# Layer 0 dense/scatter split moved from column 1000 to 1150, with window zones shrunk from five units to one and the slot schedule recosted

A Trainium2 kernel in raw Bass, reviewed for correctness before it was run.

## The reference

~~~python
import numpy as np
import jax
import jax.numpy as jnp
def _softmax(x, axis=-1):
    return jax.nn.softmax(x, axis=axis)
def _gelu(x):
    return jax.nn.gelu(x, approximate=True)
def _silu(x):
    return jax.nn.silu(x)
def _sigmoid(x):
    return jax.nn.sigmoid(x)
def _layernorm(x, axis=-1, eps=1e-05):
    m = jnp.mean(x, axis=axis, keepdims=True)
    v = jnp.var(x, axis=axis, keepdims=True)
    return (x - m) / jnp.sqrt(v + eps)
def _scatter_add(tgt, idx, src, axis=0):
    return tgt.at[idx].add(src)
def _segment_sum(src, seg, n):
    return jax.ops.segment_sum(src, seg, n)
kernel_name = 'mk_gnn_resnorm_d4_gnn_r16_92e58b'
def setup_inputs(seed: int=0):
    np.random.seed(seed)
    _w = jnp.asarray
    def _rec_inputs():
        import jax
        import jax.numpy as jnp
        _gk = jax.random.key(seed)
        x = 0.0002542 + 0.9999 * jax.random.normal(jax.random.fold_in(_gk, 1), (12500, 64), jnp.float32)
        src = jax.random.randint(jax.random.fold_in(_gk, 2), (400000,), 0, 12500, jnp.int32)
        dst = jnp.minimum((12500 * jax.random.uniform(jax.random.fold_in(_gk, 3), (400000,)) ** 2.0).astype(jnp.int32), 199999)
        _o = jnp.argsort(dst, stable=True)
        src = src[_o]
        dst = dst[_o]
        edge_type_2 = jax.random.randint(jax.random.fold_in(_gk, 13), (400000,), 0, 2, jnp.int32)
        edge_weight = jax.random.uniform(jax.random.fold_in(_gk, 14), (400000,), jnp.float32, 0.0, 0.999999)
        edge_weight_n2 = jax.random.uniform(jax.random.fold_in(_gk, 15), (400000,), jnp.float32, 0.0, 0.999999)
        return (x, src, dst, edge_type_2, edge_weight, edge_weight_n2)
    x, src, dst, edge_type_2, edge_weight, edge_weight_n2 = _rec_inputs()
    def _L0_gnn_setup():
        import jax, jax.numpy as jnp
        import numpy as np
        N_ENTITIES = 12500
        N_RELATIONS = 2
        EMBED_DIM = 64
        N_EDGES = 125000
        key = jax.random.key(seed)
        k1, k2, k3, k4, k5, k6, k7, k8 = jax.random.split(key, 8)
        edge_index = jax.random.randint(k1, (2, N_EDGES), 0, N_ENTITIES, dtype=jnp.int32)
        edge_type = jax.random.randint(k2, (N_EDGES,), 0, N_RELATIONS, dtype=jnp.int32)
        entity_emb = jax.random.normal(k3, (N_ENTITIES, EMBED_DIM), dtype=jnp.float32)
        relation_emb = jax.random.normal(k4, (N_RELATIONS, EMBED_DIM), dtype=jnp.float32)
        att_w = jax.random.normal(k5, (2 * EMBED_DIM, 1), dtype=jnp.float32) * 0.08
        att_b = jax.random.normal(k6, (1,), dtype=jnp.float32) * 0.08
        W_w = jax.random.normal(k7, (EMBED_DIM, EMBED_DIM), dtype=jnp.float32) * 0.12
        W_b = jax.random.normal(k8, (EMBED_DIM,), dtype=jnp.float32) * 0.12
        return {'edge_index': edge_index, 'edge_type': edge_type, 'entity_emb': entity_emb, 'relation_emb': relation_emb, 'att_w': att_w, 'att_b': att_b, 'W_w': W_w, 'W_b': W_b}
    _L0_gnn_all = _L0_gnn_setup()
    _L0_gnn_in = {k: v for k, v in _L0_gnn_all.items() if k in ('relation_emb', 'att_w', 'att_b', 'W_w', 'W_b')}
    del _L0_gnn_all
    def _L1_gnn_setup():
        import jax, jax.numpy as jnp
        import numpy as np
        N_NODES = 6250
        N_EDGES = 100000
        IN_FEATS = 64
        OUT_FEATS = 64
        key = jax.random.key(seed)
        k_x, k_src, k_dst, k_w = jax.random.split(key, 4)
        x = jax.random.normal(k_x, (N_NODES, IN_FEATS), dtype=jnp.float32)
        src = jax.random.randint(k_src, (N_EDGES,), 0, N_NODES, dtype=jnp.int64)
        dst = jax.random.randint(k_dst, (N_EDGES,), 0, N_NODES, dtype=jnp.int64)
        bound = 1.0 / np.sqrt(IN_FEATS)
        W = jax.random.uniform(k_w, (OUT_FEATS, IN_FEATS), dtype=jnp.float32, minval=-bound, maxval=bound)
        b = jnp.zeros((OUT_FEATS,), dtype=jnp.float32)
        return {'x': x, 'src': src, 'dst': dst, 'W': W, 'b': b}
    _L1_gnn_all = _L1_gnn_setup()
    _L1_gnn_in = {k: v for k, v in _L1_gnn_all.items() if k in ('W', 'b')}
    del _L1_gnn_all
    def _L2_gnn_setup():
        import jax, jax.numpy as jnp
        import numpy as np
        N_NODES = 3125
        N_EDGES = 100000
        N_FEAT = 64
        key = jax.random.key(seed)
        k1, k2, k3 = jax.random.split(key, 3)
        x = jax.random.normal(k1, (N_NODES, N_FEAT), dtype=jnp.float32)
        edge_index = jax.random.randint(k2, (2, N_EDGES), 0, N_NODES, dtype=jnp.int64)
        edge_weights = jax.random.uniform(k3, (N_EDGES,), dtype=jnp.float32)
        return {'x': x, 'edge_index': edge_index, 'edge_weights': edge_weights}
    _L2_gnn_all = _L2_gnn_setup()
    _L2_gnn_in = {k: v for k, v in _L2_gnn_all.items() if k in ()}
    del _L2_gnn_all
    def _L3_gnn_setup():
        import jax, jax.numpy as jnp
        import numpy as np
        N_NODES = 6250
        N_EDGES = 100000
        D_FEAT = 64
        key = jax.random.key(seed)
        k1, k2, k3, k4 = jax.random.split(key, 4)
        inputs = jax.random.normal(k1, (N_NODES, D_FEAT), dtype=jnp.float32)
        eidx = jax.random.randint(k2, (2, N_EDGES), 0, N_NODES, dtype=jnp.int32)
        enorm = jax.random.uniform(k3, (N_EDGES,), dtype=jnp.float32)
        esgn = jax.random.normal(k4, (N_EDGES,), dtype=jnp.float32)
        return {'inputs': inputs, 'eidx': eidx, 'enorm': enorm, 'esgn': esgn}
    _L3_gnn_all = _L3_gnn_setup()
    _L3_gnn_in = {k: v for k, v in _L3_gnn_all.items() if k in ()}
    del _L3_gnn_all
    return {'x': x, 'src': src, 'dst': dst, 'edge_type_2': edge_type_2, 'edge_weight': edge_weight, 'edge_weight_n2': edge_weight_n2, 'L0_gnn_relation_emb': _L0_gnn_in['relation_emb'], 'L0_gnn_att_w': _L0_gnn_in['att_w'], 'L0_gnn_att_b': _L0_gnn_in['att_b'], 'L0_gnn_W_w': _L0_gnn_in['W_w'], 'L0_gnn_W_b': _L0_gnn_in['W_b'], 'L1_gnn_W': _L1_gnn_in['W'], 'L1_gnn_b': _L1_gnn_in['b']}
def reference(x, src, dst, edge_type_2, edge_weight, edge_weight_n2, L0_gnn_relation_emb, L0_gnn_att_w, L0_gnn_att_b, L0_gnn_W_w, L0_gnn_W_b, L1_gnn_W, L1_gnn_b):
    import jax
    import jax.numpy as jnp
    def _L0_gnn_ref(edge_index, edge_type, entity_emb, relation_emb, att_w, att_b, W_w, W_b):
        import jax, jax.numpy as jnp
        import numpy as np
        N_ENTITIES = 12500
        N_RELATIONS = 2
        EMBED_DIM = 64
        N_EDGES = 125000
        head = entity_emb[edge_index[0]]
        tail = entity_emb[edge_index[1]]
        rel = relation_emb[edge_type]
        head_rel = jnp.concatenate([head, rel], axis=-1)
        att_scores = jax.nn.sigmoid(head_rel @ att_w + att_b)
        neighbor_emb = att_scores * tail
        aggr_emb = jax.ops.segment_sum(neighbor_emb, edge_index[0], num_segments=N_ENTITIES)
        return jnp.tanh(aggr_emb @ W_w.T + W_b)
    def _L1_gnn_ref(x, src, dst, W, b):
        import jax, jax.numpy as jnp
        import numpy as np
        N_NODES = 6250
        N_EDGES = 100000
        IN_FEATS = 64
        OUT_FEATS = 64
        n = x.shape[0]
        agg = jax.ops.segment_sum(x[src], dst, num_segments=n)
        deg = jax.ops.segment_sum(jnp.ones(src.shape, x.dtype), dst, num_segments=n)
        h = jnp.where(deg[:, None] > 0, agg, x)
        return h @ W.T + b
    def _L2_gnn_ref(x, edge_index, edge_weights):
        import jax, jax.numpy as jnp
        import numpy as np
        N_NODES = 3125
        N_EDGES = 100000
        N_FEAT = 64
        src = edge_index[0]
        tgt = edge_index[1]
        messages = x[src] * edge_weights[:, None]
        out = jax.ops.segment_sum(messages, tgt, num_segments=x.shape[0])
        return out
    def _L3_gnn_ref(inputs, eidx, enorm, esgn):
        import jax, jax.numpy as jnp
        import numpy as np
        N_NODES = 6250
        N_EDGES = 100000
        D_FEAT = 64
        sidx, tidx = (eidx[0], eidx[1])
        message = inputs[sidx] * (esgn * enorm)[:, None]
        res = jax.ops.segment_sum(message, tidx, num_segments=inputs.shape[0])
        return res
    edge_index = jnp.stack([src, dst])
    x = _layernorm(x + _L0_gnn_ref(edge_index, edge_type_2, x, L0_gnn_relation_emb, L0_gnn_att_w, L0_gnn_att_b, L0_gnn_W_w, L0_gnn_W_b), axis=-1)
    x = _layernorm(x + _L1_gnn_ref(x, src, dst, L1_gnn_W, L1_gnn_b), axis=-1)
    x = _layernorm(x + _L2_gnn_ref(x, edge_index, edge_weight), axis=-1)
    x = _layernorm(x + _L3_gnn_ref(x, edge_index, edge_weight, edge_weight_n2), axis=-1)
    return x
_drawn_inputs = setup_inputs
def setup_inputs(seed=0):
    import zlib
    import numpy as np
    out = dict(_drawn_inputs(seed))
    spreads = {'L1_gnn_b': (0.0, 0.1)}
    factors = {}
    for name, (base, spread) in spreads.items():
        noise = np.random.default_rng([zlib.crc32(name.encode()), seed]).standard_normal(out[name].shape)
        drawn = base * np.exp(spread * noise) if base else spread * noise
        out[name] = jnp.asarray(drawn.astype(out[name].dtype))
    for name, factor in factors.items():
        out[name] = (out[name] * factor).astype(out[name].dtype)
    return out
~~~

## The kernel before

This version passed the check below.

Parts that the change does not touch are left out, as marked.

~~~python
import concourse.bass as bass
from concourse import mybir
from concourse.alu_op_type import AluOpType as ALU
from contextlib import ExitStack
F32, I32, I16, BF16 = mybir.dt.float32, mybir.dt.int32, mybir.dt.int16, mybir.dt.bfloat16
ACT = mybir.ActivationFunctionType
AX = mybir.AxisListType
ds = bass.ds
P = 128
N, F, E = 12500, 64, 400000
C = E // P
GC = 5
NG = C // GC
Q = 125
CQ = C // Q
HQ = CQ // GC
GE = GC * P
T = (N + P - 1) // P
NP = T * P
LAST = N - (T - 1) * P
BT_ = 7
NB = T // BT_
BN = BT_ * P
KEYS = 2 * NP
ROWS = KEYS + P
EPS = 1e-5
NTAB = 3
XW = F + 1
CD = 1350
NT = (C - CD) // GC
G0 = CD // GC
D = 5
DT = D * T
WD = 64
WC = 94
FAR = 65536.0
NOWHERE = 1048576.0
R = 6
OHR = 3
BR = 10
PSD = 4
FZ = 14
C0 = 1000
G00 = C0 // GC
NT0 = NG - G00
MSGS = 2
IDXS = 4
UZ = 5
PARTS = [(0, 200, (5,), 4), (200, 300, (3, 2), 4), (300, 500, (2, 2, 1), 4), (500, 700, (1, 1, 1, 1, 1), 3),
         (700, 1050, (1, 1, 1, 1, 1), 4), (1050, CD, (1, 1, 1, 1, 1), D)]
BLOCKS = [(g + sum(parts[:i]), k) for a, b, parts, _ in PARTS for g in range(a, b, GC) for i, k in enumerate(parts)]
NBLK = len(BLOCKS)
BLOCK_OF = [b for b, (_, k) in enumerate(BLOCKS) for _ in range(k)]
def rows_of(c):
    return next((d for _, b, _, d in PARTS if c < b), WD)
ROWS_OF = [rows_of(c) for c, _ in BLOCKS]
NB0 = BLOCK_OF[C0 - 1] + 1
def segments(blocks_n, width, slack):
    first, base = [], None
    for b in range(blocks_n):
        at = N * (BLOCKS[b][0] / C) ** 2
        if base is None or at - base > width - D - slack:
            first.append(b)
            base = at
    return first + [blocks_n], [s for s, (a, z) in enumerate(zip(first, first[1:] + [blocks_n])) for _ in range(a, z)]
SEGS, SEG_OF = segments(NBLK, WC, 4)
NSEG = len(SEGS) - 1
SEGS0, SEG_OF0 = segments(NB0, WD, 6)
NS0 = len(SEGS0) - 1
def slots(seg_of, block_cost, zone_cost, zones_per, slots_n, first):
    blocks_n, segs_n = len(seg_of), seg_of[-1] + 1
    per = (sum(block_cost) + segs_n * zones_per * zone_cost) / (slots_n - 6 - first)
    blocks, zones = [0], [0]
    b = z = 0
    spent = 0.0
    for n in range(slots_n):
        due = per * (n + 1 - first)
        while spent < due and z < segs_n * zones_per and b and z < zones_per * (seg_of[b - 1] + 1) and \
                (b == blocks_n or seg_of[b] != seg_of[b - 1]) and b == blocks[-1]:
            z += 1
            spent += zone_cost
        while spent < due and b < blocks_n and (b == 0 or seg_of[b] == seg_of[b - 1] or
                                                (z == zones_per * seg_of[b] and b == blocks[-1])):
            b += 1
            spent += block_cost[b - 1]
        blocks.append(b)
        zones.append(z)
    assert b == blocks_n and z == segs_n * zones_per
    return blocks, zones
def trailing_slots(block_cost, zone_cost):
    work = []
    for s_ in range(NSEG + 1):
        blocks = list(range(SEGS[s_], SEGS[s_ + 1])) if s_ < NSEG else []
        zones = [(max(len(blocks) // 5, 2) + z * len(blocks) * 7 // (10 * FZ), z) for z in range(FZ if s_ else 0)]
        for i, b in enumerate(blocks):
            work += [(zone_cost, False) for at, _ in zones if at == i] + [(block_cost[b], True)]
        work += [(zone_cost, False) for at, _ in zones if at >= len(blocks)]
    per = sum(cost for cost, _ in work) / (NT - 6)
    blocks, zones = [0], [0]
    i, spent = 0, 0.0
    for n in range(NT):
        b, z = blocks[-1], zones[-1]
        while i < len(work) and spent < per * (n + 1):
            cost, is_block = work[i]
            if not is_block and z % FZ == 0 and zones[-1] < z:
                break
            spent, i, b, z = spent + cost, i + 1, b + is_block, z + (not is_block)
        blocks.append(b)
        zones.append(z)
    assert blocks[-1] == NBLK and zones[-1] == NSEG * FZ
    for s_ in range(2, NSEG):
        freed = next(n for n in range(NT) if zones[n + 1] >= (s_ - 1) * FZ)
        assert freed < next(n for n in range(NT) if blocks[n + 1] > SEGS[s_])
    return blocks, zones
BLOCK_END, ZONE_END = trailing_slots(
    [max(0.17 * k * d, 0.12 * k * d + 0.14 * d + 0.2) for (_, k), d in zip(BLOCKS, ROWS_OF)], 1.5)
QD, QT = 170, 45
NQD, NQT = -(-CD // QD), -(-NT // QT)
def lists_in(per_layer, l, q):
    n = [2, 3, 3]
    return 16 * (sum(n[k] * len(range(q % 2, per_layer, 2)) for k in range(l)) + n[l] * (q // 2 + 1))
NU = -(-T // 4)
BLOCK0_END, ZONE0_END = slots(SEG_OF0, [0.13 * k * d + 0.24 * d for (_, k), d in zip(BLOCKS[:NB0], ROWS_OF)],
                              11.0, NU // UZ, NT0, 8)
def gathered(l, n):
    per_layer = (NT - n % R + R - 1) // R
    return (l * per_layer + n // R + 1) * 16 * GC
def padded(n):
    return -(-n // 8) * 8
ND, ND0, NTT = padded(NBLK), padded(NB0), padded(NT)
NCB = CD - C0
XB_AT = [min(n for n in range(NT0) if BLOCK0_END[n + 1] > SEGS0[s_]) for s_ in range(NS0)]
def landed(n):
    return [16 * (1 + len(range(k, n, NTAB))) for k in range(NTAB)]
def xw_loads(n):
    return 16 * sum(GC if G00 + m < G0 else 1 for m in range(n % 2, n + 1, 2))
SLICES = [(0, 32), (32, 64), (64, 84), (84, T)]
ZONES = [(z * T // FZ, (z + 1) * T // FZ) for z in range(FZ)]
def program(nc, x, src, dst, edge_type_2, edge_weight, edge_weight_n2, rel, att_w, att_b, W0, b0, W1, b1, out):
    ctx = ExitStack()
    with ctx:
        def sb(name, shape, dt=F32):
            return ctx.enter_context(nc.sbuf_tensor(name, shape, dt))
        def sem(name):
            return ctx.enter_context(nc.semaphore(name))
        tables = [nc.dram_tensor(f"table{k}", (ROWS, F), F32, kind="Internal").ap() for k in range(NTAB)]
        xt = [nc.dram_tensor(f"xt{l}", (NP, F), F32, kind="Internal").ap() for l in range(3)]
        key_rows = nc.dram_tensor("key_rows", (NG, GE), I16, kind="Internal").ap()
        cmin_d = nc.dram_tensor("cmin_d", (1, C), I32, kind="Internal").ap()
        base_d = nc.dram_tensor("base_d", (1, C), F32, kind="Internal").ap()
        bad_d = nc.dram_tensor("bad_d", (E,), F32, kind="Internal").ap()
        nbad_d = nc.dram_tensor("nbad_d", (1, 4 * NG), I32, kind="Internal").ap()
        nq_d = nc.dram_tensor("nq_d", (1, Q), F32, kind="Internal").ap()
        src_d, dst_d = (nc.dram_tensor(f"{n}_d", (P, C), F32, kind="Internal").ap() for n in ("src", "dst"))
        w_d = nc.dram_tensor("w_d", (2, P, C), F32, kind="Internal").ap()
        AR = 11700
        mem = sb("mem", [P, AR + 2 * CQ * P + 4 * C])
        big = mem[:, AR:AR + 2 * CQ * P + 2 * C]
        src_i, dst_l = (mem[:, AR + 2 * CQ * P + k * C:AR + 2 * CQ * P + (k + 1) * C] for k in (2, 3))
        src_i = src_i.bitcast(I32)
        y = big[:, 0:2 * CQ * P]
        w1_c, w12_c = (big[:, 2 * CQ * P + k * C:2 * CQ * P + (k + 1) * C] for k in range(2))
        dinfo = sb("dinfo", [1, ND + ND0 + NTT + 64 + 32 + padded(NCB)], I16)
        xs = sb("xs", [P, T * XW])
        acc = sb("acc", [P, NP])
        arena = mem[:, 0:AR]
        key_f = arena[:, 0:C]
        same = arena[:, 3125:3765].bitcast(BF16)
        oh = arena[:, 3765:4085].bitcast(BF16)
        keyb = arena[:, 4085:4725].bitcast(I16)
        bts = arena[0:WD, 4725:4725 + GE]
        msg = arena[:, 5365:5365 + MSGS * GC * F]
        blk0 = arena[:, 6005:6005 + BR * DT // 2].bitcast(BF16)
        lo0 = arena[:, 8455:8455 + BR * P].bitcast(BF16)
        at_sb = [arena[:, 9735 + p * 512:9735 + (p + 1) * 512] for p in range(2)]
        xb = [arena[:, 10759 + p * P:10759 + (p + 1) * P] for p in range(2)]
        xw = [arena[0:WD, 11015 + p * GC * F:11015 + (p + 1) * GC * F] for p in range(2)]
        iota_i = arena[:, 9735:9735 + DT].bitcast(I32)
        zeros = arena[:, 8455:8455 + ROWS * F // P // 16]
        tsum = arena[:, 2910:2910 + BN]
        zb = arena[:, 4702:4702 + BT_ * F]
        hb = arena[:, 5150:5150 + BT_ * F]
        GW = GC * XW
        gbuf = arena[:, 0:R * GW]
        OW = GC * WD
        ohr = arena[:, 1950:1950 + OHR * OW]
        blk = arena[:, 2910:2910 + BR * DT]
        los = arena[:, 7810:7810 + BR * P]
        lo_d = arena[:, 9090:9090 + GC * P]
        own = [arena[:, 3806 + p * BT_ * F:3806 + (p + 1) * BT_ * F] for p in range(2)]
        squares = [[arena[:, 5598 + p * BT_ * F:5598 + (p + 1) * BT_ * F] for p in range(2)]] + \
                  [[arena[:, 4702 + p * BT_ * F:4702 + (p + 1) * BT_ * F] for p in range(2)]] * 3
        zT = [arena[0:F, 3806:3806 + BN], arena[0:F, 2910:2910 + BN]]
        badg = arena[0:1, 2910:2910 + 4 * NG].bitcast(I32)
        fix_oh = los[:, 0:P]
        fkey = arena[:, 5500:5500 + P // 2].bitcast(I16)
        fkcol = arena[:, 5564:5565].bitcast(I16)[:, 0:1]
        fkf = arena[:, 5565:5566]
        fsame = arena[:, 5600:5600 + P]
        frow = arena[:, 5728:5728 + F]
        fmsg = arena[:, 5792:5792 + F]
        fcol = sb("fcol", [P, 2], I32)
        fbad = sb("fbad", [P, 1])
        fdst = sb("fdst", [P, 1])
        fw = sb("fw", [P, 1])
        tot_i = sb("tot_i", [1, 4], I32)
        zero_c = sb("zero_c", [P, 1])
        rep = sb("rep", [P, GC])
        trash = sb("trash", [P, GC])
        idx = sb("idx", [P, IDXS * GC], I32)
        rep7 = sb("rep7", [P, BT_])
        iota_f = sb("iota_f", [P, P])
        iota2 = sb("iota2", [P, 2 * P])
        ident = sb("ident", [P, P])
        lower = sb("lower", [P, P], BF16)
        trash_i = sb("trash_i", [P, 1], I32)
        trash_f = sb("trash_f", [P, 1])
        w_in = sb("w_in", [F, 2 * F])
        w0T = sb("w0T", [F, F])
        w1T = sb("w1T", [F + 1, F + 1])
        bias = sb("bias", [P, 2 * F])
        attw = sb("attw", [P, 2 * F])
        relb = sb("relb", [P, 2 * F])
        attb = sb("attb", [P, 1])
        relc = sb("relc", [P, 2])
        att = sb("att", [P, 2 * T])
        zatt = sb("zatt", [P, T])
        stat = sb("stat", [P, 3 * T])
        cmin = sb("cmin", [Q, CQ], I32)
        base_q = sb("base_q", [Q, CQ])
        nb_q = sb("nb_q", [Q, HQ])
        nq = sb("nq", [Q, 1])
        nb_i = sb("nb_i", [Q, HQ * 4], I32)
        wlim = sb("wlim", [Q, 1])
        epsc = sb("epsc", [P, 1])
        raw = [acc[0:Q, k * CQ * P:(k + 1) * CQ * P] for k in range(3)] + \
              [y[0:Q, k * CQ * P:(k + 1) * CQ * P] for k in range(2)]
        r_dst, r_src, r_key, r_w, r_w2 = raw
        key16 = acc[0:Q, 3 * CQ * P:3 * CQ * P + CQ * P // 2].bitcast(I16)
        cm_i = w1_c[0:1, :].bitcast(I32)
        cm_f = w12_c[0:1, :]
        brow = w1_c[0:1, :]
        bmin, segb, boff = (arena[0:1, 3125 + k * ND:3125 + k * ND + NBLK] for k in range(3))
        rows0 = 3125 + 3 * ND
        segb0, boff0 = (arena[0:1, rows0 + k * ND0:rows0 + k * ND0 + NB0] for k in range(2))
        gmin = arena[0:1, rows0 + 2 * ND0:rows0 + 2 * ND0 + NT]
        rows1 = rows0 + 2 * ND0 + NTT
        sbase, sbase0 = arena[0:1, rows1:rows1 + NSEG], arena[0:1, rows1 + 64:rows1 + 64 + NS0]
        nq_row = stat[0:1, 0:Q]
        offs_i, offs0_i, cols_i, bases_i, bases0_i, cbase_i = (
            dinfo[:, sum(m[:k]):sum(m[:k + 1])] for m in [(ND, ND0, NTT, 64, 32, padded(NCB))] for k in range(6))
        si = y[:, 0:CD].bitcast(I32)
        badr = r_src
        kd = dst_l[:, 0:CD]
        nslo = src_i[:, 0:CD].bitcast(F32)
        nkt = key_f[:, 0:C0]
        DENSE_AT = 9730
        dense = [mem[:, DENSE_AT + p * WC * T:DENSE_AT + (p + 1) * WC * T] for p in range(2)]
        LISTS_AT = DENSE_AT + 2 * WC * T
        kd_q, nslo_q, wd_q, src_q, dst_q, wt_q = ([mem[:, at + p * n:at + (p + 1) * n] for p in range(2)] for n, at in (
            [(QD, LISTS_AT + 2 * k * QD) for k in range(3)] + [(QT * GC, LISTS_AT + 6 * QD + 2 * k * QT * GC) for k in range(3)]))
        assert LISTS_AT + 6 * (QD + QT * GC) <= AR + 2 * CQ * P + 4 * C
        win = big[:, 0:2 * WD * T]
        stage = [big[:, 2 * CQ * P + p * NTAB * BN:2 * CQ * P + (p + 1) * NTAB * BN] for p in range(2)]
        ps = ctx.enter_context(nc.psum_tensor("ps", [P, 4096], F32))
        BK = 512
        ps_bt = ps[0:WD, 0:GE]
        ps_m = ps[:, 2 * BK:2 * BK + GC * F]
        ps_pair = [ps[:, (3 + 2 * p) * BK:(5 + 2 * p) * BK] for p in range(2)]
        ps_tr0 = [ps[:, (3 + p) * BK:(4 + p) * BK] for p in range(2)]
        ps_s = [ps[:, (5 + p) * BK:(6 + p) * BK] for p in range(2)]
        ps_d = [ps[:, k * BK:k * BK + DT] for k in (0, 1, 2, 6)]
        ps_w = [ps[:, (3 + p) * BK:(3 + p) * BK + WD] for p in range(2)]
        ps_f = ps[:, 5 * BK:5 * BK + WC]
        ps_x = ps[:, 5 * BK + 2 * P:5 * BK + 3 * P]
        iota_p = ps[:, 7 * BK:7 * BK + DT]
        ps_T = ps[0:F, 0:BN]
        ps_B = [ps[:, (2 + p) * BK:(2 + p) * BK + BT_ * F] for p in range(2)]
        ps_O = [ps[:, (6 - p) * BK:(6 - p) * BK + BT_ * (F + 1)] for p in range(2)]
        const_done, ld_dst, ld_st, ld_w, ld_c, ld_x, xpad = (sem(n) for n in (
            "const_done", "ld_dst", "ld_st", "ld_w", "ld_c", "ld_x", "xpad"))
        key16_done, keyrow_w, list_done, tr_done, dch, zeros_done = (sem(n) for n in (
            "key16_done", "keyrow_w", "list_done", "tr_done", "dch", "zeros_done"))
        ev = [sem("ev_dve"), sem("ev_act")]
        wt_ps, wt_done = sem("wt_ps"), sem("wt_done")
        keyb_in = [sem(f"keyb_in{p}") for p in range(2)]
        xw_in = [sem(f"xw_in{p}") for p in range(2)]
        xb_in = [sem(f"xb_in{p}") for p in range(2)]
        same_done, bt_done, bts_done, m_done, msg_done, idx_done, rep_done = (sem(n) for n in (
            "same_done", "bt_done", "bts_done", "m_done", "msg_done", "idx_done", "rep_done"))
        scat = [sem(f"scat{k}") for k in range(NTAB)]
        blk0_done, lo0_done, lo0_step, blk0_sum, d0_add = (sem(n) for n in (
            "blk0_done", "lo0_done", "lo0_step", "blk0_sum", "d0_add"))
        at_ps, at_done, s_sum, s_add, cleared0, codes_done, xb_zero = (sem(n) for n in (
            "at_ps", "at_done", "s_sum", "s_add", "win_cleared", "codes_done", "xb_zero"))
        w_saved, keys_done, lists_saved, dense_zero = (sem(n) for n in (
            "w_saved", "keys_done", "lists_saved", "dense_zero"))
        dl_in, tl_in = ([sem(f"{n}{p}") for p in range(2)] for n in ("dl_in", "tl_in"))
        z_done, zt_ps, zt_sb, b_done = ([sem(f"{n}{l}") for l in range(2)] for n in
                                        ("z_done", "zt_ps", "zt_sb", "b_done"))
        hb_done, th_done, y_done = sem("hb_done"), sem("th_done"), sem("y_done")
        tb_in = [sem(f"tb_in{p}") for p in range(2)]
        cmin_done, row_w, row_l, base_done, rows_done = (sem(n) for n in (
            "cmin_done", "row_w", "row_l", "base_done", "rows_done"))
        bad_done, bad_w, nb_done, nq_w, nq_l, tot_done = (sem(n) for n in (
            "bad_done", "bad_w", "nb_done", "nq_w", "nq_l", "tot_done"))
        passed = sem("passed")
        sum_done, e0, e0x, att_c, att_z = (sem(n) for n in ("sum_done", "e0", "e0x", "att_c", "att_z"))
        gath = [sem(f"gath{p}") for p in range(R)]
        blk_done, lo_done, blk_sum, d_add = ([sem(f"{n}{l}") for l in range(3)] for n in
                                             ("blk_done", "lo_done", "blk_sum", "d_add"))
        flush_done, cleared, f_add = ([sem(f"{n}{l}") for l in range(3)] for n in ("flush_done", "cleared", "f_add"))
        oh_done, agg_done, acc_add = ([sem(f"{n}{l}") for l in range(3)] for n in ("oh_done", "agg_done", "acc_add"))
        oh_plain, acc_zero, main_end = sem("oh_plain"), sem("acc_zero"), sem("main_end")
        lo_step = sem("lo_step")
        fix_free, fix_row, fix_ld, fix_g, fix_one, fix_mm = (sem(n) for n in (
            "fix_free", "fix_row", "fix_ld", "fix_g", "fix_one", "fix_mm"))
        f0_free, f0_row, f0_ld, f0_x, f0_same, f0_mm, f0_msg, f0_s = (sem(n) for n in (
            "f0_free", "f0_row", "f0_ld", "f0_x", "f0_same", "f0_mm", "f0_msg", "f0_s"))
        o_done, o_used = ([sem(f"{n}{l}") for l in range(3)] for n in ("o_done", "o_used"))
        yl_done = sem("yl_done")
        ln, sq_done, sd_done, var_done, cen_done, x_new, x_out = (sem(n) for n in (
            "ln", "sq_done", "sd_done", "var_done", "cen_done", "x_new", "x_out"))
        block = ctx.enter_context(nc.Block())
# ... lines 325 to 370 left out
        def _(sp):
# ... lines 372 to 397 left out
            bases = Row(sp, "sp_s", bases0_i, N - WD)
            for n in range(NT0):
                g = G00 + n
                kw = rows_of(g * GC)
# ... lines 402 to 430 left out
                for s_ in range(NS0):
                    if n == XB_AT[s_]:
                        if s_ >= 2:
                            sp.wait_ge(s_sum, NU * (s_ - 1))
                        at = bases.value(s_)
                        for t in range(2):
# ... lines 437 to 441 left out
            with sp.If(fix.total() > 0):
                for k in range(NTAB):
                    sp.wait_ge(scat[k], landed(NT0 * GC)[k])
                sp.wait_ge(f0_free, 1)
                sp.dma_start(badg, nbad_d).then_inc(f0_row, 16)
# ... lines 447 to 462 left out
            for k in range(NTAB):
                sp.wait_ge(scat[k], landed(NT0 * GC)[k])
            sp.wait_ge(s_add, NU * NS0)
            sp.wait_ge(cleared0, NS0 * NU // UZ)
            for b in range(NB):
                if b >= 2:
# ... lines 469 to 535 left out
        def _(pool):
# ... lines 537 to 553 left out
            for k in range(NTAB):
                pool.dma_start(tables[k].rearrange("r f -> (r f)").rearrange("(p a b) -> p a b", p=P, a=16),
                               zeros.unsqueeze(1).to_broadcast([P, 16, ROWS * F // P // 16])).then_inc(scat[k], 16)
            for n in range(NT0):
                pool.wait_ge(msg_done, n + 1)
                pool.wait_ge(idx_done, n + 1)
# ... lines 560 to 569 left out
            with pool.If(fix.total() > 0):
                pool.wait_ge(f0_row, 16)
                pool.wait_ge(scat[0], landed(NT0 * GC)[0])
                pool.reg_mov(fix.n, 0)
                with pool.Fori(0, NG) as g:
# ... lines 575 to 626 left out
        def _(act):
# ... lines 628 to 647 left out
            def codes_up_to(i, added):
                while i < C0 // GC and (i < BR // GC or BLOCK_OF[(i - BR // GC) * GC + GC - 1] < added):
                    codes(i)
                    i += 1
                return i
            def turned(u):
                act.wait_ge(at_ps, u + 1)
                if u >= 2:
                    act.wait_ge(s_sum, u - 1)
                w = min(4, T - u % NU * 4) * P
                act.copy(at_sb[u % 2][:, 0:w], ps_tr0[u % 2][:, 0:w]).then_inc(at_done, 1)
            def zone_clear0(z):
                i = z % (NU // UZ) * UZ * 4
                at = win[:, i * P:min(i + UZ * 4, T) * P]
                act.copy(at, zero_c[:, :].to_broadcast([P, at.shape[1]])).then_inc(cleared0, 1)
            code = 0
            for n in range(NT0):
                act.wait_ge(bt_done, n + 1)
                if n:
# ... lines 667 to 669 left out
                for z in range(ZONE0_END[n], ZONE0_END[n + 1]):
                    for u in range(z * UZ, (z + 1) * UZ):
                        turned(u)
                    zone_clear0(z)
# ... lines 674 to 759 left out
        def _(pe):
# ... lines 761 to 779 left out
            def block_sums0(b):
# ... lines 781 to 786 left out
                if s_:
                    pe.wait_ge(s_add, NU * s_)
                w = ROWS_OF[b] * T
                for k in range(parts):
# ... lines 791 to 797 left out
            def turn(u):
                s_, i = u // NU, u % NU
                if i == 0:
                    pe.wait_ge(d0_add, SEGS0[s_ + 1])
# ... lines 802 to 806 left out
            def key_sums(u):
                s_, i = u // NU, u % NU
                pe.wait_ge(at_done, u + 1)
                if i == 0:
# ... lines 811 to 816 left out
                last.then_inc(s_sum, 1)
            for n in range(NT0):
                kw = rows_of((G00 + n) * GC)
                pe.wait_ge(same_done, n + 1)
# ... lines 821 to 827 left out
                for z in range(ZONE0_END[n], ZONE0_END[n + 1]):
                    turn(z * UZ)
                    for u in range(z * UZ + 1, (z + 1) * UZ):
                        turn(u)
                        key_sums(u - 1)
                    key_sums((z + 1) * UZ - 1)
                for b in range(BLOCK0_END[n], BLOCK0_END[n + 1]):
                    block_sums0(b)
# ... lines 836 to 884 left out
            for l in range(3):
                M = F + 1 if l == 0 else F
# ... lines 887 to 961 left out
        def _(dve):
# ... lines 963 to 1031 left out
            v.wait_ge(base_done, 1)
            v.tensor_copy(cbase_i[:, 0:NCB], brow[:, C0:CD]).then_inc(rows_done, 1)
            v.wait_ge(const_done, 4)
            v.tensor_copy(iota_f[:, :], iota_i[:, 0:P])
# ... lines 1036 to 1088 left out
            def dense_codes():
                link(v.tensor_copy(si[:, 0:C0], nkt))
                link(v.tensor_single_scalar(si[:, 0:C0], si[:, 0:C0], 2 * P - 1, ALU.bitwise_and))
                link(v.tensor_single_scalar(nkt, si[:, 0:C0], -1.0, ALU.mult))
                v.sem_inc(codes_done, 1)
            def dense_keys(lo, hi, room):
# ... lines 1095 to 1148 left out
            def block_add0(b):
                s_ = SEG_OF0[b]
                if b == SEGS0[s_]:
                    v.wait_ge(cleared0, s_ * (NU // UZ))
                rows = ROWS_OF[b]
                at = win_t[:, :, :, ds(offs0.value(b), rows)]
# ... lines 1155 to 1159 left out
            def key_add(u):
                s_, i = u // NU, u % NU
                w = min(4, T - 4 * i) * P
                at = acc[:, i * 4 * P:i * 4 * P + w]
# ... lines 1164 to 1166 left out
                if s_:
                    v.wait_ge(s_add, u - NU + 1)
                v.wait_ge(s_sum, u + 1)
                if s_ == 0:
# ... lines 1171 to 1176 left out
            hot = 0
            for n in range(NT0):
                if n + 1 < NT0:
                    keys0(n + 1)
                if n == 0:
                    dense_codes()
                if n == 1:
                    for lo, hi in dense_runs(0, C0, C0):
                        dense_keys(lo, hi, y[:, 0:2 * C0])
                if n == 2:
                    bad_marks()
# ... lines 1188 to 1200 left out
                if n == G0 - G00 + 1:
                    for lo, hi in dense_runs(C0, CD, 3 * T // 2):
                        dense_keys(lo, hi, stat[:, :])
                    v.sem_inc(keys_done, 1)
                if n > 6:
                    hot = hots0_up_to(hot, BLOCK0_END[n])
                for z in range(ZONE0_END[n], ZONE0_END[n + 1]):
                    for u in range(z * UZ, (z + 1) * UZ):
                        key_add(u)
                for b in range(BLOCK0_END[n], BLOCK0_END[n + 1]):
                    block_add0(b)
                    hot = hots0_up_to(hot, b + 1)
            v.wait_ge(msg_done, NT0)
            v.sem_inc(f0_free, 1)
            fix = Fix(v, "dve_f")
# ... lines 1216 to 1320 left out
            for l in range(3):
                M = F + 1 if l == 0 else F
# ... lines 1323 to 1449 left out
_INS = ["x", "src", "dst", "edge_type_2", "edge_weight", "edge_weight_n2", "L0_gnn_relation_emb", "L0_gnn_att_w",
        "L0_gnn_att_b", "L0_gnn_W_w", "L0_gnn_W_b", "L1_gnn_W", "L1_gnn_b"]
def kernel(**inputs):
# ... lines 1453 to 1458 left out
    for name in _INS:
        a = _np.ascontiguousarray(inputs[name])
        arrays[f"in_{name}_dram"] = a
        args.append(nc.dram_tensor(f"in_{name}_dram", a.shape, _mybir.dt.from_np(a.dtype), kind="ExternalInput").ap())
    args.append(nc.dram_tensor("out_0_dram", (N, F), F32, kind="ExternalOutput").ap())
# ... lines 1464 to 1467 left out
~~~

## The change

The change widens the part of layer 0 that is summed through dense one-hot blocks from 1000 to 1150 edge columns, so 30 fewer groups take the slower gather-and-scatter path. Window zones shrink from five four-tile units to one, so turning, summing and clearing a finished window spreads evenly over the remaining slots. The zone cost falls from 11.0 to 2.2 to match, and the schedule, tables and buffers follow from the constants.

~~~diff
--- before.py
+++ after.py
@@ -39,14 +39,14 @@
 OHR = 3
 BR = 10
 PSD = 4
 FZ = 14
-C0 = 1000
+C0 = 1150
 G00 = C0 // GC
 NT0 = NG - G00
 MSGS = 2
 IDXS = 4
-UZ = 5
+UZ = 1
 PARTS = [(0, 200, (5,), 4), (200, 300, (3, 2), 4), (300, 500, (2, 2, 1), 4), (500, 700, (1, 1, 1, 1, 1), 3),
          (700, 1050, (1, 1, 1, 1, 1), 4), (1050, CD, (1, 1, 1, 1, 1), D)]
 BLOCKS = [(g + sum(parts[:i]), k) for a, b, parts, _ in PARTS for g in range(a, b, GC) for i, k in enumerate(parts)]
 NBLK = len(BLOCKS)
@@ -120,9 +120,9 @@
     n = [2, 3, 3]
     return 16 * (sum(n[k] * len(range(q % 2, per_layer, 2)) for k in range(l)) + n[l] * (q // 2 + 1))
 NU = -(-T // 4)
 BLOCK0_END, ZONE0_END = slots(SEG_OF0, [0.13 * k * d + 0.24 * d for (_, k), d in zip(BLOCKS[:NB0], ROWS_OF)],
-                              11.0, NU // UZ, NT0, 8)
+                              2.2, NU // UZ, NT0, 8)
 def gathered(l, n):
     per_layer = (NT - n % R + R - 1) // R
     return (l * per_layer + n // R + 1) * 16 * GC
 def padded(n):
~~~

## The check

The check is the build for the chip, then a run in the instruction-level simulator with its race detector on. The run must end, and the outputs must be finite and agree with the reference within bounds. The ways it can end:

A. it passes
B. a data race: two accesses to the same memory (SBUF, PSUM or DRAM) that nothing orders, a PSUM bank conflict among them
C. a semaphore race: a wait that different increments can meet, or an increment or clear that is not ordered with a wait and can change what the wait sees
D. deadlock or hang: instructions wait on each other for ever, whether the build finds the cycle, the simulator stops, or the run times out
E. NaN or inf turns up in an output or on the way
F. wrong values: finite, but they differ from the reference by more than the check allows
G. a read of memory that was never written or still holds another tile's data, or an access out of bounds
H. the build refuses the kernel: no space, an operand or instruction that the hardware rules do not allow, or a check of the builder such as low-precision accumulation
I. the chip stops the program with an error

## The review, before the run

**Derived constants.** C0=1150 gives G00=230, NT0=395 and NCB=200. NB0 = 40+40+120+200+350+100 = 850, so ND0 = padded(850) = 856; it was 704. With UZ=1 and NU=25 there are 25 zones per segment.

**Segments.** `segments(NB0, WD, 6)` opens a segment when 0.00128·c² has advanced by more than 53. The starts are 0, 205, 290, 355, 410, 459, 503, …, 984, 1005, 1026, 1046, 1066, 1086, 1105, 1124, 1143. So NS0 = 32, up from 24. `bases0_i` holds exactly 32, so that field just fits. `dinfo` stays at 2568 elements (ND0 gains 152, the NCB field loses 152), so SBUF allocation does not change.

**Schedule.** Block cost is about 1377 and zone cost is 800·2.2 = 1760, which over 381 slots is about 8.23 per slot. Work ends near slot 389 of 395, so the assert in `slots` holds. `XB_AT` is strictly increasing, because a segment's zones cannot share a slot with its last blocks.

**Zones with UZ=1.**
- `zone_clear0(z)` clears four tiles. `turned(u)` has already waited for `at_ps` u+1, so the PE has finished reading them.
- The last zone is clipped to T=98.
- `cleared0` rises 25 per segment. `block_add0` waits for `s_ * (NU // UZ)`, and SP's final wait is 800. Both match.
- PE runs `turn(u)` then `key_sums(u)`. That is less overlapped than before, but ACT's copy sits between them in ACT's own order, so there is no cycle.
- `at_sb` reuse is guarded by `s_sum` u-1. Blocks reuse the PSUM banks of `ps_tr0` and `ps_s` only after `s_add >= NU * s_`.

**Row count.** Columns 1050 to 1149 have D=5 rows, new to layer 0's dense path. The width is 490, and both `blk0` (BR·DT bf16) and a 512-wide bank hold it.

**Scratch rooms.** `y[:, 0:2 * C0]` is 2300 of 6400 columns, and `nkt` is inside `key_f`. The second `dense_keys` still follows the last dense group by the same distance.

**Arena overlays: least trusted.** The one-row setup arrays are packed by running sums that include ND0:
- rows0 = 3125 + 3·1056 = 6293.
- rows1 = 6293 + 2·856 + 360 = 8365.
- `sbase0 = arena[0:1, rows1 + 64:rows1 + 64 + NS0]` therefore covers columns 8429 to 8460.

`zeros = arena[:, 8455:8455 + ROWS * F // P // 16]` covers 8455 to 9242. Before the change rows1 was 8061 and `sbase0` was 8125 to 8148, clear of it. Now bases 26 to 31 sit on the first six words of `zeros` in partition 0.

`zeros` is the source of Pool's three large table-clearing DMAs, counted on `scat[k]`. The bases are computed during setup, before `bases0_i` is filled. No visible line makes that row arithmetic wait for `scat`, and nothing in the old layout required it. If `zeros` is cleared early, as the separate `zeros_done` suggests, the write of `sbase0` is unordered with DMAs still reading those bytes. Segment bases could also leak into the tables. If instead the fill comes from another engine, fill and bases can overwrite each other. Only a fill placed after the bases are consumed would be harmless, and the fill's line is not shown. This would come in setup, well before slot 8.

**Second doubt.** The rate of 8.23 puts three five-column blocks (15 columns) into slot 8, where the old rate gave at most two. The `lo0` ring holds ten columns. DVE refills `blk0` per block with `hots0_up_to(hot, b + 1)`. If ACT calls `codes_up_to` only once per slot with the old block end, PE would hang; the call is not shown.

**Numerics.** Segment slack is still 6 rows against a drift of about one row, and out-of-range edges go to the fix path.

Chances: A 0.13, B 0.68, C 0.01, D 0.08, E 0.01, F 0.06, G 0.02, H 0.01, I 0.00.
Forecast: B

## The result

The version failed with a data race.

~~~text
RaceCondition: Single-core race (core 0)
WRITE(mem) without proper synchronization with prior op READ(mem) that updates scat0 to 16, but this WRITE only waited on scat0 >= 0. The prior op is SDMA packets on SWDGE queue 0 (qPoolDynamic) engines 0,1,2,3,4,5,6,7,8,9,10,11,12,13,14,15 (#0 on engine 0).
Prior Instruction I-6072 :  PL DMACopy wait:S[ld_w]>=32 out=[dt.float32@table0_set:[[788, 2048], [1, 1], [1, 788]]] in=[dt.float32@mem_set+8455:[[30600, 128], [0, 16], [1, 788]]] queue=qPoolDynamic mode=Copy oob_is_err=True cce_op=AluOpType.bypass single_packet=False ant_dge_precooked=False  update:S[scat0]+=16
Current Instruction I-105470 : DVE TensorCopy out=[dt.float32@mem_set+8455:[[30600, 1], [1, 1]]] in=[dt.float32@mem_set+3871:[[30600, 1], [1, 1]]] 
~~~

## The repair

A later version passed the same check. Against the failing version:

~~~diff
--- before.py
+++ after.py
@@ -239,20 +239,21 @@
         key16 = acc[0:Q, 3 * CQ * P:3 * CQ * P + CQ * P // 2].bitcast(I16)
         cm_i = w1_c[0:1, :].bitcast(I32)
         cm_f = w12_c[0:1, :]
         brow = w1_c[0:1, :]
         bmin, segb, boff = (arena[0:1, 3125 + k * ND:3125 + k * ND + NBLK] for k in range(3))
         rows0 = 3125 + 3 * ND
         segb0, boff0 = (arena[0:1, rows0 + k * ND0:rows0 + k * ND0 + NB0] for k in range(2))
         gmin = arena[0:1, rows0 + 2 * ND0:rows0 + 2 * ND0 + NT]
         rows1 = rows0 + 2 * ND0 + NTT
-        sbase, sbase0 = arena[0:1, rows1:rows1 + NSEG], arena[0:1, rows1 + 64:rows1 + 64 + NS0]
+        sbase, sbase0 = arena[0:1, rows1:rows1 + NSEG], arena[0:1, rows1 + 32:rows1 + 32 + NS0]
         nq_row = stat[0:1, 0:Q]
+        assert NSEG <= 32 and NS0 <= 32 and rows1 + 32 + NS0 <= 8455
         offs_i, offs0_i, cols_i, bases_i, bases0_i, cbase_i = (
             dinfo[:, sum(m[:k]):sum(m[:k + 1])] for m in [(ND, ND0, NTT, 64, 32, padded(NCB))] for k in range(6))
         si = y[:, 0:CD].bitcast(I32)
         badr = r_src
         kd = dst_l[:, 0:CD]
         nslo = src_i[:, 0:CD].bitcast(F32)
         nkt = key_f[:, 0:C0]
         DENSE_AT = 9730
         dense = [mem[:, DENSE_AT + p * WC * T:DENSE_AT + (p + 1) * WC * T] for p in range(2)]
~~~

## Why

The fault is in the overlay arithmetic of the arena, reached through `C0 = 1150`. The one-row setup arrays start at column 3125, and the first three, of ND columns each, end at `rows0 = 3125 + 3 * ND`. They are followed by two arrays of ND0 columns, then `gmin`, then the bases.

With C0 = 1150 there are 850 layer-0 blocks, so ND0 is 856 where it was 704. ND is 1056 and NTT is 360 in both versions. So rows0 = 6293 and rows1 = 6293 + 1712 + 360 = 8365, where it was 8061.

`sbase0` is `arena[0:1, rows1 + 64:rows1 + 64 + NS0]`. NS0 has risen from 24 to 32, so it covers columns 8429 to 8460. `zeros` starts at 8455 and is ROWS·F/P/16 = 788 columns wide. The last six bases, 26 to 31, lie on the first six words of `zeros` in partition 0.

The tool message fits this word for word:
- The prior read is a Pool DMA with source `mem_set+8455:[[30600, 128], [0, 16], [1, 788]]`. That is the broadcast of `zeros` into table0, counted on `scat[0]`.
- The current write is a one-element DVE copy to `mem_set+8455`, which is `sbase0[26]`, since 8429 + 26 = 8455.
- Its source is column 3871 = 3125 + 746, which is `bmin[746]`. Block 746 is column 1046, where segment 26 begins.
- Bases 0 to 25 end at column 8454, so base 26 is the first that can conflict.

The DVE write waited only on `scat0 >= 0`, that is, on nothing. In the old layout the bases ended at 8148, well short of 8455, so the setup needed no such wait.

Both effects of C0 are needed. With the new rows1 but 24 bases, `sbase0` would have ended at 8452. `UZ = 1` and the cost 2.2 enter neither ND0 nor NS0 and have no part in the fault.

The repair changes the room for `sbase` from 64 columns to 32, so `sbase0` covers 8397 to 8428, 26 columns short of `zeros`. The two accesses then touch different bytes. This cures the fault, because no order between them is needed any more.

The added assert changes no address. Its first two terms keep `sbase` inside its 32 columns and the layer-0 bases inside the 32-element field `bases0_i`. The third stops the build if the rows reach 8455 again.

The repair leaves C0, UZ and the zone cost as they were, and that version passed. So the larger split and the finer zones pass the check once the bases are moved.

The evidence does not settle whether the DMA was still reading when the copy ran, nor whether the tables would have come out wrong. The message reports missing order, not damaged values. The DMAs for tables 1 and 2 read the same `zeros`, but the one report printed names table 0.

## On a chip

It could do harm on a chip: the Trainium skill's architecture page says engines synchronise only through semaphores and calls unsynchronised concurrent access to the same memory a real hazard. If a base were written before the DMA read that word, a nonzero float would go into a table meant to be cleared, at up to 16 places because the source row is repeated 16 times. Whether the timing would ever let that happen is not shown.

## The review in hindsight

The review forecast B and named the pair that the tool reported. The deciding step was recomputing the packed rows with the new ND0: "rows1 = 6293 + 2·856 + 360 = 8365", and then setting the end of `sbase0` against the start of `zeros`. "Now bases 26 to 31 sit on the first six words of `zeros` in partition 0" agrees with the message, whose write to column 8455 is base 26.

It was also right that nothing in the old layout required a wait on `scat`, and it kept open the case of a later fill. The run decided that point: the DMA's read came first in the checker's order and the DVE copy had no wait on it.

The second doubt, about fifteen columns in slot 8 against a ten-column ring, did not come true. The repaired version keeps the same schedule and passed. The call that would have closed it is not shown, and the review gave it little weight.

## What to carry to other kernels

When a size constant changes, recompute the end of every array placed by a running sum and compare it with the fixed address of the next overlay. A count derived from the constant can push the tail over the edge even when the tensor's total size is unchanged. Two overlays that used to be disjoint may have no wait between them, so even a few words of overlap can be a race. An assert on the end of the packed region turns such an overlap into a build error.
